# Four-layer residual graph network on 12500 nodes and 400000 edges

A Trainium2 kernel in raw Bass, and a series of changes to it. Each change is traced through the code, then its result is given.

Edges are cut into tiles of 128 and mapped to 3232 steps, each step pairing one tile with one block of 128 nodes; the loops take 202 trips of 16 steps, in four slots of four. In every layer GpSimd gathers source rows by index into `rows`, Tensor multiplies them, or messages made from them, with one-hot matrices, Vector builds those matrices and adds the results into `big`, and Scalar applies activations and copies; the sync engine loads step rows and edge attributes where a layer needs them and stores the node tables. The first layer is a software pipeline of lag 0 to 3 over slots, with a segmented running maximum in `L0E["scan"]`. Each stage's buffers come from an `ExitStack` that closes before the next stage allocates, so later stages reuse the same SBUF. Counting semaphores order the engines and the transfers: 16 for each transfer, 1 for each instruction or group of instructions.

## The inputs

The reference program's inputs, by name, type and shape:

~~~text
x: float32 [12500, 64]
src: int32 [400000]
dst: int32 [400000]
edge_attr_32: float32 [400000, 32]
L0_gnn_W1: float32 [128, 64]
L0_gnn_b1: float32 [64]
L0_gnn_W2: float32 [64, 64]
L0_gnn_b2: float32 [64]
L1_gnn_W1_l: float32 [64, 128]
L1_gnn_b1: float32 [128]
L1_gnn_W1_r: float32 [64, 128]
L1_gnn_W2_l: float32 [128, 64]
L1_gnn_b2: float32 [64]
L1_gnn_W2_r: float32 [128, 64]
L2_gnn_W1: float32 [96, 128]
L2_gnn_b1: float32 [128]
L2_gnn_W2: float32 [128, 64]
L2_gnn_b2: float32 [64]
L2_gnn_W3: float32 [128, 128]
L2_gnn_b3: float32 [128]
L2_gnn_W4: float32 [128, 64]
L2_gnn_b4: float32 [64]
~~~

## The kernel

This version passes the check below. Parts that the changes do not touch are left out, as marked.

~~~python
import numpy as np
import concourse.bass as bass
from concourse import mybir
from contextlib import ExitStack
F32 = mybir.dt.float32
BF16 = mybir.dt.bfloat16
I32 = mybir.dt.int32
I16 = mybir.dt.int16
ALU = mybir.AluOpType
ACT = mybir.ActivationFunctionType
AX = mybir.AxisListType.X
PART = 128
NODES, D = 12500, 64
EDGES, DE = 400000, 32
HID = 128
TILES = EDGES // PART
BLOCKS = -(-NODES // PART)
NODES_PAD = BLOCKS * PART
LAST_ROWS = NODES - (BLOCKS - 1) * PART
SLOT = 4
SLOTS = 4
UNROLL = SLOT * SLOTS
ITERS = -(-(TILES + BLOCKS - 1) // UNROLL)
STEPS = ITERS * UNROLL
SLOT_E = SLOT * PART
MAPPED = -(-STEPS // PART) * PART
MAP_CHUNKS = MAPPED // PART
STEP_COLS = MAPPED + UNROLL
NAT_P = 125
NAT_T = TILES // NAT_P
NAT_E = NAT_T * PART
CH = 7
CHUNKS = BLOCKS // CH
CH_N = CH * PART
BIG = 1.5e38
EPS = 1e-5
MAP_COLS = 416
MAP_MMS = MAPPED // MAP_COLS
def gnn_kernel(nc, A, out):
    ctx = ExitStack()
    with ctx:
        def sb(name, shape, dt=F32, stack=ctx):
            return stack.enter_context(nc.sbuf_tensor(name, shape, dt))
        def dram(name, shape, dt=F32):
            return nc.dram_tensor(name, shape, dt).ap()
        ctx.enter_context(nc.allow_non_contiguous_dma(reason="a few single words for each partition"))
        sems = {}
        def S(name):
            if name not in sems:
                sems[name] = ctx.enter_context(nc.semaphore(name))
            return sems[name]
        tile_table = dram("tile_table", (TILES, 4 * PART))
        tile_ends = dram("tile_ends", (2, TILES))
# ... lines 54 to 64 left out
        P_WORDS = (BLOCKS + 1) * 3 * D // 2
# ... lines 66 to 95 left out
        def acc(width):
            return big[:, 0:(BLOCKS + 1) * width].rearrange("p (g f) -> p g f", f=width)
        p_split = big[:, (BLOCKS + 1) * D:].bitcast(BF16).rearrange("p (g k f) -> p g k f", k=3, f=D)
        squares = big[:, 0:BLOCKS * D].rearrange("p (g f) -> p g f", f=D)
        ones_col = rows[:, 0, 0, D:D + 1]
        ps = ctx.enter_context(nc.psum_tensor("ps", [PART, 8, 512], F32))
        def stage(make):
            with ExitStack() as st:
                return make(lambda name, shape, dt=F32: sb(name, shape, dt, st))
        def map_bufs(a):
            return dict(raw=h_sb[:, :, :].rearrange("p g f -> p (g f)").bitcast(I32)[0:NAT_P, 0:NAT_E], cat=a("cat", [NAT_P, NAT_E + 2]),
                        ends=a("ends", [NAT_P, 2, NAT_T]), cols=a("cols", [PART, 8]), tri=a("tri", [PART, 2, PART]),
                        st_idx=a("st_idx", [PART, 2, MAP_CHUNKS], I32), cur=a("cur", [PART, 2, 1], I32),
                        got=a("got", [PART, 2, 4, PART]), rel=a("rel", [PART, 2, PART]), end=a("end", [PART, 2, PART]),
                        rel16=a("rel16", [PART, 2, PART], I16), mask16=a("mask16", [PART, 2, PART], BF16),
                        blk=a("blk", [PART, MAP_CHUNKS]))
        def l0_bufs(a):
            return dict(hc=a("hc0", [PART, CH, D]), hT=a("hT0", [D + 1, CH_N]), qst=a("qst", [PART, CH, D]),
                        pres=a("pres", [PART, CH, D]))
        def l0_loop_bufs(a):
            return dict(rel=a("rel_row", [PART, SLOTS, SLOT_E], I16), mask=a("mask_row", [D, SLOTS, SLOT_E], BF16),
                        ohT=a("ohT", [PART, SLOTS, SLOT_E], BF16), pre=a("pre", [D + 1, 2, SLOT_E]),
                        scan=a("scan", [D, 2, SLOT_E]), scanT=a("scanT", [PART, 2, SLOT, D]),
                        oh=a("oh0", [PART, 2, SLOT, PART]))
        def sum_bufs(a):
            return dict(oh=a("oh_sum", [PART, SLOTS, SLOT, PART]))
        def l1_bufs(a):
            return dict(cat=a("cat1", [PART, CH, 2 * D]), catT=a("catT", [PART, CH_N]), h1T=a("h1T", [PART, CH_N]),
                        zst=a("zst", [PART, CH, D]))
        def l2_pre_bufs(a):
            return dict(hc=a("hc2", [PART, CH, D]), hT=a("hT2", [D + 1, CH_N]), rst=a("rst", [PART, CH, HID]))
        def l2_loop_bufs(a):
            return dict(oh=a("oh2", [PART, SLOTS, SLOT, PART]), ea=a("ea", [DE, SLOTS, SLOT, PART]),
                        act=a("act2", [PART, 2, SLOT, HID]))
        def l2_post_bufs(a):
            return dict(m=a("m2", [PART, CH, HID]), hi=a("hi", [PART, CH, D + 1]), mT=a("mT", [PART, CH_N]),
                        hT=a("hTi", [D + 1, CH_N]), aT=a("aT", [D, CH_N]), gT=a("gT", [PART, CH_N]))
        MP, L0, L0E, SUM, L1, L2R, L2E, L2P = (stage(m) for m in (
            map_bufs, l0_bufs, l0_loop_bufs, sum_bufs, l1_bufs, l2_pre_bufs, l2_loop_bufs, l2_post_bufs))
        block = ctx.enter_context(nc.Block())
        SUM_LAYERS = {"l1a": (h1_table, D + 1), "l1b": (z_table, D), "l3": (h3_table, D)}
        def finish(sp):
            sp.wait_ge(S("result"), 1)
            sp.dma_start(out[0:(BLOCKS - 1) * PART, :].rearrange(blocked, p=PART), x_sb[:, 0:BLOCKS - 1, :]
                         ).then_inc(S("out_stored"), 16)
            sp.dma_start(out[(BLOCKS - 1) * PART:, :], x_sb[0:LAST_ROWS, BLOCKS - 1, :]).then_inc(S("out_stored"), 16)
            sp.wait_ge(S("out_stored"), 32)
        @block.sync
        def _(sp):
# ... lines 145 to 204 left out
            for b in range(2):
                sp.wait_ge(S(f"map_stored{b}"), 16 * MAP_CHUNKS)
            def edge_rows(i, s, first):
                n = i * SLOTS + s
                if not first:
                    sp.wait_ge(S("l0_ohT"), n - SLOTS + 1)
                v0 = i * UNROLL + s * SLOT
                sp.dma_start(L0E["rel"][:, s, :], step_rel[bass.ds(v0, SLOT), :].rearrange("v e -> (v e)").unsqueeze(0)
                             .to_broadcast([PART, SLOT_E])).then_inc(S(f"l0_rel{s}"), 16)
                if not first:
                    sp.wait_ge(S("l0_scan"), n - SLOTS + 1)
                sp.dma_start(L0E["mask"][:, s, :], step_mask[bass.ds(v0, SLOT), :].rearrange("v e -> (v e)").unsqueeze(0)
                             .to_broadcast([D, SLOT_E])).then_inc(S(f"l0_mask{s}"), 16)
            sp.wait_ge(S("q_stored"), 16 * CHUNKS)
            sp.wait_ge(S("l0_piece"), 4 * CHUNKS)
            for s in range(SLOTS):
                edge_rows(0, s, True)
            with sp.Fori(1, ITERS) as i:
                for s in range(SLOTS):
                    edge_rows(i, s, False)
            sp.wait_ge(S("l1a_h"), 1)
            sp.dma_start(h1_table.rearrange(blocked, p=PART), h_sb[:, :, :]).then_inc(S("l1a_table"), 16)
            with sp.Fori(0, CHUNKS) as c:
                sp.wait_ge(S("z_staged"), c + 1)
                sp.dma_start(z_table[bass.ds(c * CH_N, CH_N), :].rearrange(blocked, p=PART), L1["zst"][:, :, :]
                             ).then_inc(S("z_stored"), 16)
            with sp.Fori(0, CHUNKS) as c:
                sp.wait_ge(S("r_staged"), c + 1)
                sp.dma_start(r_table[bass.ds(c * CH_N, CH_N), :].rearrange(blocked, p=PART), L2R["rst"][:, :, :]
                             ).then_inc(S("r_stored"), 16)
            sp.dma_start(tile_row[:, 0:MAPPED], step_rows[0:1, :]).then_inc(S("tiles_back"), 16)
            sp.wait_ge(S("tiles_back"), 16)
            def attributes(i, s, first):
                _, tiles = nc.values_load_multi_w_load_instructions(
                    tile_row[:, bass.ds(i * UNROLL + s * SLOT, SLOT)], engines=[sp.engine], min_val=0, max_val=TILES - 1)
                if not first:
                    sp.wait_ge(S("l2_pre"), (i - 1) * SLOTS + s + 1)
                for k in range(SLOT):
                    sp.dma_start(L2E["ea"][:, s, k, :], A["edge_attr_T"][bass.ds(tiles[k], 1), :, :]
                                 .rearrange("o f e -> (o f) e")).then_inc(S(f"l2_ea{s}"), 16)
            sp.wait_ge(S("r_stored"), 16 * CHUNKS)
            for s in range(SLOTS):
                attributes(0, s, True)
            with sp.Fori(1, ITERS) as i:
                for s in range(SLOTS):
                    attributes(i, s, False)
            sp.wait_ge(S("l3_h"), 1)
            sp.dma_start(h3_table.rearrange(blocked, p=PART), h_sb[:, :, :]).then_inc(S("l3_table"), 16)
            finish(sp)
        @block.gpsimd
        def _(pool):
            nc.gpsimd.memset(x_sb[:, BLOCKS - 1, :], 0.0).then_inc(S("x_zeroed"), 1)
            nc.gpsimd.iota(iota_f[:, :], [[1, PART]], base=0, channel_multiplier=0,
                           allow_small_or_imprecise_dtypes=True).then_inc(S("iotas"), 1)
            nc.gpsimd.iota(iota_p[:, :], [[0, 1]], base=0, channel_multiplier=1,
                           allow_small_or_imprecise_dtypes=True).then_inc(S("iotas"), 1)
            pool.wait_ge(S("table_stored"), 16)
            with pool.Fori(0, MAP_CHUNKS // 2) as i:
                for b in range(2):
                    pool.wait_ge(S("map_idx"), 2 * i + b + 1)
                    pool.sem_inc(S("map_begun"), 1)
                    nc.gpsimd.indirect_dma_start(
                        out=MP["got"][:, b, :, :].rearrange("p k e -> p (k e)"), out_offset=None, in_=tile_table,
                        in_offset=bass.IndirectOffsetOnAxis(MP["cur"][:, b, :], 0)).then_inc(S(f"map_got{b}"), 16)
            def gathers(layer, table, width):
                with pool.Fori(0, ITERS) as i:
                    for s in range(SLOTS):
                        pool.wait_ge(S(f"{layer}_idx"), i * SLOTS + s + 1)
                        pool.sem_inc(S(f"{layer}_begun"), 1)
                        for k in range(SLOT):
                            nc.gpsimd.indirect_dma_start(
                                out=rows[:, s, k, 0:width], out_offset=None, in_=table,
                                in_offset=bass.IndirectOffsetOnAxis(idx[:, s, k:k + 1], 0)).then_inc(S(f"{layer}_rows{s}"), 16)
            pool.wait_ge(S("q_stored"), 16 * CHUNKS)
            gathers("l0", q_table, D)
            pool.wait_ge(S("l1a_table"), 16)
            gathers("l1a", h1_table, D)
            pool.wait_ge(S("z_stored"), 16 * CHUNKS)
            gathers("l1b", z_table, D)
            pool.wait_ge(S("r_stored"), 16 * CHUNKS)
            gathers("l2", r_table, HID)
            pool.wait_ge(S("l3_table"), 16)
            gathers("l3", h3_table, D)
        @block.scalar
        def _(act):
            def indices(layer, i, s):
                nc.scalar.copy(idx[:, s, :], src_st[:, bass.ds(i * UNROLL + s * SLOT, SLOT)]).then_inc(S(f"{layer}_idx"), 1)
            def standard_deviation(layer):
                act.wait_ge(S(f"{layer}_var"), 1)
                nc.scalar.activation(small[:, 2, :], small[:, 1, :], ACT.Sqrt, bias=eps_t[:, :],
                                     scale=1.0 / D).then_inc(S(f"{layer}_std"), 1)
            act.wait_ge(S("w_zeroed"), 1)
            with act.Fori(0, MAP_CHUNKS // 2) as i:
                for b in range(2):
                    c = i * 2 + b
                    act.wait_ge(S("map_turned"), c + 1)
# ... lines 301 to 312 left out
            def relu0(n, s, i):
                act.wait_ge(S("l0_pre"), n + 1)
                if not isinstance(n, int) or n >= 2:
                    act.wait_ge(S("l0_msg"), n - 1)
                nc.scalar.activation(L0E["pre"][0:D, s % 2, :], ps[0:D, s % 2, :], ACT.Relu).then_inc(S("l0_relu"), 1)
                indices("l0", i + 1, s)
            def turned0(m, s):
                act.wait_ge(S("l0_turn"), m + 1)
                if not isinstance(m, int) or m >= 2:
                    act.wait_ge(S("l0_ends"), m - 1)
                nc.scalar.copy(L0E["scanT"][:, s % 2, :, :],
                               ps[:, 4 + s % 2, 0:SLOT * D].rearrange("p (k f) -> p k f", f=D)
                               ).then_inc(S("l0_turned"), 1)
            for s in range(SLOTS):
                indices("l0", 0, s)
            for s in range(SLOTS):
                relu0(s, s, 0)
                if s >= 2:
                    turned0(s - 2, s)
            with act.Fori(1, ITERS) as i:
                for s in range(SLOTS):
                    relu0(i * SLOTS + s, s, i)
                    turned0(i * SLOTS + (s - 2), s)
            for m in range(ITERS * SLOTS - 2, ITERS * SLOTS):
                turned0(m, m % SLOTS)
            def sums(layer):
                for s in range(SLOTS):
                    indices(layer, 0, s)
                with act.Fori(0, ITERS) as i:
                    for s in range(SLOTS):
                        act.wait_ge(S(f"{layer}_sum"), i * SLOTS + s + 1)
                        indices(layer, i + 1, s)
            standard_deviation("l1a")
            sums("l1a")
            with act.Fori(0, CHUNKS) as c:
                act.wait_ge(S("l1_cat"), c + 1)
                nc.scalar.copy(L1["catT"][:, :], ps[:, 0:2, :].rearrange("p b f -> p (b f)")[:, 0:CH_N]).then_inc(S("l1_catT"), 1)
                act.wait_ge(S("l1_hid"), c + 1)
                for b in range(2):
                    ins = nc.scalar.activation(L1["h1T"][:, b * CH_N // 2:(b + 1) * CH_N // 2], ps[:, 2 + b, 0:CH_N // 2],
                                               ACT.Relu, bias=b1_col[:, :])
                ins.then_inc(S("l1_h1T"), 1)
                act.wait_ge(S("l1_zy"), c + 1)
                nc.scalar.copy(L1["zst"][:, :, :], ps[:, 4:6, :].rearrange("p b (g f) -> p (b g) f", f=2 * D)[:, 0:CH, 0:D]
                               ).then_inc(S("z_staged"), 1)
                act.wait_ge(S("z_stored"), c * 16 + 16)
            sums("l1b")
            standard_deviation("l2")
            with act.Fori(0, CHUNKS) as c:
                act.wait_ge(S("l2_hT"), c + 1)
                nc.scalar.copy(L2R["hT"][0:D, :], ps[0:D, 0:2, :].rearrange("p b f -> p (b f)")[:, 0:CH_N]).then_inc(S("l2_hT_out"), 1)
                act.wait_ge(S("l2_r"), c + 1)
                nc.scalar.copy(L2R["rst"][:, :, :], ps[:, 2:4, :].rearrange("p b (g f) -> p (b g) f", f=HID)[:, 0:CH, :]
                               ).then_inc(S("r_staged"), 1)
                act.wait_ge(S("r_stored"), c * 16 + 16)
            def relu2(n, s, i):
                act.wait_ge(S("l2_pre"), n + 1)
                if not isinstance(n, int) or n >= 2:
                    act.wait_ge(S("l2_sum"), n - 1)
                nc.scalar.activation(L2E["act"][:, s % 2, :, :].rearrange("p k f -> p (k f)"), ps[:, s % 2, :], ACT.Relu
                                     ).then_inc(S("l2_relu"), 1)
                indices("l2", i + 1, s)
            for s in range(SLOTS):
                indices("l2", 0, s)
            for s in range(SLOTS):
                relu2(s, s, 0)
            with act.Fori(1, ITERS) as i:
                for s in range(SLOTS):
                    relu2(i * SLOTS + s, s, i)
            with act.Fori(0, CHUNKS) as c:
                act.wait_ge(S("l2_mT"), c + 1)
                nc.scalar.copy(L2P["mT"][:, :], ps[:, 0:2, :].rearrange("p b f -> p (b f)")[:, 0:CH_N])
                nc.scalar.copy(L2P["hT"][:, :], ps[0:D + 1, 2:4, :].rearrange("p b f -> p (b f)")[:, 0:CH_N]).then_inc(S("l2_mT_out"), 1)
                act.wait_ge(S("l2_agg"), c + 1)
                nc.scalar.copy(L2P["aT"][:, :].rearrange("p (b f) -> p b f", b=2), ps[0:D, 4:6, 0:CH_N // 2]).then_inc(S("l2_aT"), 1)
                act.wait_ge(S("l2_g"), c + 1)
                nc.scalar.activation(L2P["gT"][:, :].rearrange("p (b f) -> p b f", b=2), ps[:, 6:8, 0:CH_N // 2], ACT.Relu,
                                     bias=b3_col[:, :]).then_inc(S("l2_gT"), 1)
            standard_deviation("l3")
            sums("l3")
        @block.vector
        def _(dve):
            chain = [0]
            def link(ins):
                chain[0] += 1
                ins.then_inc(S("dve_chain"), 1)
                dve.wait_ge(S("dve_chain"), chain[0])
            def broadcast(ap, shape):
                return ap.unsqueeze(len(shape) - 1).to_broadcast(shape)
            vec = nc.vector
            vec.memset(src_st[:, MAPPED:], 0)
            vec.memset(rel_st[:, MAPPED:], -1.0)
            vec.memset(end_st[:, MAPPED:], -1.0)
# ... lines 406 to 425 left out
            link(vec.tensor_copy(cat[:, 1:NAT_E + 1], MP["raw"]))
            dve.sem_inc(S("raw_used"), 1)
            here = cat[:, 1:NAT_E + 1]
            vec.tensor_copy(table[:, :, 1, :], tiled(here))
# ... lines 430 to 456 left out
            for m in range(MAP_MMS):
# ... lines 458 to 461 left out
                link(vec.tensor_scalar(block_row[:, cols], ps[0:1, 2 * (m % 2) + 1, 0:MAP_COLS], 1.0, float(BLOCKS),
                                       ALU.subtract, ALU.min))
                dve.sem_inc(S("steps_read"), 1)
            dve.sem_inc(S("steps_mapped"), 1)
            dve.wait_ge(S("steps_turned"), 16)
            link(vec.tensor_scalar(MP["blk"][:, :], MP["st_idx"][:, 1, :], float(PART), None, ALU.mult))
# ... lines 468 to 484 left out
            for b in range(2):
                map_chunk(0, b, True, False)
            with dve.Fori(1, MAP_CHUNKS // 2 - 1) as i:
                for b in range(2):
                    map_chunk(i, b, False, False)
            for b in range(2):
                map_chunk(MAP_CHUNKS // 2 - 1, b, False, True)
            def centred(layer):
                link(vec.tensor_reduce(small[:, 0, :], x_sb[:, :, :], AX, ALU.add))
                link(vec.tensor_scalar(small[:, 0, :], small[:, 0, :], 1.0 / D, None, ALU.mult))
                link(vec.tensor_tensor(h_sb[:, :, :], x_sb[:, :, :], broadcast(small[:, 0, :], [PART, BLOCKS, D]), ALU.subtract))
                link(vec.tensor_tensor(squares, h_sb[:, :, :], h_sb[:, :, :], ALU.mult))
                vec.tensor_reduce(small[:, 1, :], squares, AX, ALU.add).then_inc(S(f"{layer}_var"), 1)
                dve.wait_ge(S(f"{layer}_std"), 1)
                link(vec.reciprocal(small[:, 3, :], small[:, 2, :]))
            def normed(out_ap, g0, n):
                return vec.scalar_tensor_tensor(out_ap, h_sb[:, bass.ds(g0, n), :], 0.0,
                                                broadcast(small[:, 3, bass.ds(g0, n)], [PART, n, D]), ALU.max, ALU.mult)
            def clear(width):
                link(vec.memset(big[:, 0:(BLOCKS + 1) * width], 0.0))
            def blocks_of(i, s):
                _, got = nc.values_load_multi_w_load_instructions(
                    block_row[:, bass.ds(i * UNROLL + s * SLOT, SLOT)], engines=[dve.engine], min_val=0, max_val=BLOCKS)
                return got
            def one_hot(out_ap, source, i, s):
                v0 = i * UNROLL + s * SLOT
                return vec.tensor_tensor(out_ap, iota_f[:, :].unsqueeze(1).to_broadcast([PART, SLOT, PART]),
                                         source[:, bass.ds(v0, SLOT)].unsqueeze(2).to_broadcast([PART, SLOT, PART]), ALU.is_equal)
            def add_up(layer, width, i, s, bank, m):
                got = blocks_of(i, s)
                for k in range(SLOT):
                    target = acc(width)[:, bass.ds(got[k], 1), :].rearrange("p o f -> p (o f)")
                    vec.tensor_tensor(target, target, bank[:, k * width:(k + 1) * width], ALU.add).then_inc(S(f"{layer}_added"), 1)
                    dve.wait_ge(S(f"{layer}_added"), m * SLOT + k + 1)
# ... lines 519 to 541 left out
            link(vec.memset(L0E["scan"][:, :, :], -BIG))
            def ohT0(n, s, i):
                dve.wait_ge(S(f"l0_rel{s}"), i * 16 + 16)
                if not isinstance(n, int) or n >= SLOTS:
                    dve.wait_ge(S("l0_pre"), n - SLOTS + 1)
                vec.tensor_scalar(L0E["ohT"][:, s, :], L0E["rel"][:, s, :], iota_p[:, :], None, ALU.is_equal).then_inc(S("l0_ohT"), 1)
            def scan0(m, s, i):
                dve.wait_ge(S("l0_msg"), m + 1)
                dve.wait_ge(S(f"l0_mask{s}"), i * 16 + 16)
                if not isinstance(m, int) or m >= 2:
                    dve.wait_ge(S("l0_turn"), m - 1)
                if not isinstance(m, int) or m >= 1:
                    dve.wait_ge(S("l0_scan"), m)
                vec.tensor_tensor_scan(L0E["scan"][:, s % 2, :], L0E["mask"][:, s, :], ps[0:D, 2 + s % 2, :],
                                       L0E["scan"][:, (s + 1) % 2, SLOT_E - 1:SLOT_E], ALU.min, ALU.max).then_inc(S("l0_scan"), 1)
            def ends0(m, s, i):
                if not isinstance(m, int) or m >= 2:
                    dve.wait_ge(S("l0_ends"), m - 1)
                one_hot(L0E["oh"][:, s % 2, :, :], end_st, i, s).then_inc(S("l0_oh"), 1)
            def add0(m, s, i):
                dve.wait_ge(S("l0_ends"), m + 1)
                add_up("l0", D, i, s, ps[:, 6 + s % 2, :], m)
            def slot0(i, s, only=None):
                for lag, work in ((0, ohT0), (1, scan0), (2, ends0), (3, add0)):
                    sl, it = (s - lag) % SLOTS, i + (-1 if s < lag else 0)
                    m = i * SLOTS + (s - lag)
                    if isinstance(m, int) and not 0 <= m < ITERS * SLOTS:
                        continue
                    work(m, sl, it)
            for s in range(SLOTS):
                slot0(0, s)
            with dve.Fori(1, ITERS) as i:
                for s in range(SLOTS):
                    slot0(i, s)
            for s in range(3):
                slot0(ITERS, s)
            link(vec.tensor_tensor(x_sb[:, :, :], x_sb[:, :, :], acc(D)[:, 0:BLOCKS, :], ALU.add))
            def sums(layer, width):
                clear(width)
                for s in range(SLOTS):
                    one_hot(SUM["oh"][:, s, :, :], rel_st, 0, s).then_inc(S(f"{layer}_oh"), 1)
                with dve.Fori(0, ITERS) as i:
                    for s in range(SLOTS):
                        dve.wait_ge(S(f"{layer}_sum"), i * SLOTS + s + 1)
                        add_up(layer, width, i, s, ps[:, s, :], i * SLOTS + s)
                        one_hot(SUM["oh"][:, s, :, :], rel_st, i + 1, s).then_inc(S(f"{layer}_oh"), 1)
            centred("l1a")
            link(normed(h_sb[:, :, :], 0, BLOCKS))
            dve.sem_inc(S("l1a_h"), 1)
            sums("l1a", D + 1)
            sums1 = acc(D + 1)
            degrees = sums1[:, 0:BLOCKS, D:D + 1].rearrange("p g o -> p (g o)")
# ... lines 594 to 596 left out
            with dve.Fori(0, CHUNKS) as c:
                vec.tensor_tensor(L1["cat"][:, :, 0:D], sums1[:, bass.ds(c * CH, CH), 0:D],
                                  broadcast(deg_inv[:, bass.ds(c * CH, CH)], [PART, CH, D]), ALU.mult)
                vec.tensor_copy(L1["cat"][:, :, D:2 * D], h_sb[:, bass.ds(c * CH, CH), :]).then_inc(S("l1_nodes"), 1)
                dve.wait_ge(S("z_staged"), c + 1)
                vec.tensor_tensor(h_sb[:, bass.ds(c * CH, CH), :],
                                  ps[:, 4:6, :].rearrange("p b (g f) -> p (b g) f", f=2 * D)[:, 0:CH, D:2 * D],
                                  b2_row[:, :].unsqueeze(1).to_broadcast([PART, CH, D]), ALU.add).then_inc(S("l1_y"), 1)
                dve.wait_ge(S("l1_y"), c + 1)
            dve.wait_ge(S("z_stored"), 16 * CHUNKS)
            sums("l1b", D)
            link(vec.tensor_tensor(h_sb[:, :, :], h_sb[:, :, :], x_sb[:, :, :], ALU.add))
            link(vec.tensor_tensor(x_sb[:, :, :], acc(D)[:, 0:BLOCKS, :], broadcast(deg_inv[:, :], [PART, BLOCKS, D]), ALU.mult))
            link(vec.tensor_tensor(x_sb[:, :, :], x_sb[:, :, :], h_sb[:, :, :], ALU.add))
            centred("l2")
            link(normed(h_sb[:, :, :], 0, BLOCKS))
            vec.memset(L2R["hT"][D:D + 1, :], 1.0)
            with dve.Fori(0, CHUNKS) as c:
                vec.tensor_copy(L2R["hc"][:, :, :], h_sb[:, bass.ds(c * CH, CH), :]).then_inc(S("l2_h"), 1)
                dve.wait_ge(S("l2_hT"), c + 1)
            clear(HID)
            dve.wait_ge(S("r_staged"), CHUNKS)
            dve.wait_ge(S("r_stored"), 16 * CHUNKS)
            for s in range(SLOTS):
                one_hot(L2E["oh"][:, s, :, :], rel_st, 0, s).then_inc(S("l2_oh"), 1)
            with dve.Fori(0, ITERS) as i:
                for s in range(SLOTS):
                    dve.wait_ge(S("l2_sum"), i * SLOTS + s + 1)
                    add_up("l2", HID, i, s, ps[:, 2 + s % 2, :], i * SLOTS + s)
                    one_hot(L2E["oh"][:, s, :, :], rel_st, i + 1, s).then_inc(S("l2_oh"), 1)
            with dve.Fori(0, CHUNKS) as c:
                g = bass.ds(c * CH, CH)
                vec.tensor_tensor(L2P["m"][:, :, :], acc(HID)[:, g, :], broadcast(deg_inv[:, g], [PART, CH, HID]), ALU.mult)
                vec.tensor_copy(L2P["hi"][:, :, 0:D], h_sb[:, g, :])
                vec.tensor_copy(L2P["hi"][:, :, D:D + 1], has_edge[:, g].unsqueeze(2)).then_inc(S("l2_nodes"), 1)
                dve.wait_ge(S("l2_out"), c + 1)
                y = ps[:, 0, 0:CH * D].rearrange("p (g f) -> p g f", f=D)
                vec.tensor_tensor(x_sb[:, g, :], x_sb[:, g, :], y, ALU.add).then_inc(S("l2_x"), 1)
                dve.wait_ge(S("l2_x"), c + 1)
            link(vec.tensor_tensor(x_sb[:, :, :], x_sb[:, :, :], b4_row[:, :].unsqueeze(1).to_broadcast([PART, BLOCKS, D]), ALU.add))
            centred("l3")
            link(normed(h_sb[:, :, :], 0, BLOCKS))
            dve.sem_inc(S("l3_h"), 1)
            sums("l3", D)
            link(vec.tensor_tensor(x_sb[:, :, :], x_sb[:, :, :], acc(D)[:, 0:BLOCKS, :], ALU.add))
            dve.sem_inc(S("result"), 1)
        @block.tensor
        def _(pe):
            mm = nc.tensor.matmul
            pe.wait_ge(S("w_zeroed"), 1)
            pe.wait_ge(S("consts"), 1)
            pe.wait_ge(S("block_steps"), 1)
            mm(ps[:, 0, 0:1], MP["tri"][:, 0, :], MP["cols"][:, 4:5], start=True, stop=True).then_inc(S("block_begin"), 1)
            pe.wait_ge(S("block_shift"), 1)
            mm(ps[:, 0, 1:2], MP["tri"][:, 1, :], MP["cols"][:, 6:7], start=True, stop=True).then_inc(S("block_delta"), 1)
# ... lines 652 to 660 left out
            def map_chunk(i, b, first):
                pe.wait_ge(S("map_rows"), i * 2 + b + 1)
                if not first:
                    pe.wait_ge(S("map_done"), i * 2 + b - 1)
                for k, edges in enumerate((MP["got"][:, b, 0, :], MP["rel"][:, b, :], MP["end"][:, b, :])):
                    ins = nc.tensor.transpose(ps[:, b, k * PART:(k + 1) * PART], edges, ident[:, :])
                ins.then_inc(S("map_turned"), 1)
            for b in range(2):
                map_chunk(0, b, True)
            with pe.Fori(1, MAP_CHUNKS // 2) as i:
                for b in range(2):
                    map_chunk(i, b, False)
            pe.wait_ge(S("map_done"), MAP_CHUNKS)
            turned = lambda rows_, b0, k: ps[0:rows_, b0 + k // 4, (k % 4) * PART:(k % 4 + 1) * PART]
            with pe.Fori(0, CHUNKS) as c:
                pe.wait_ge(S("l0_h"), c + 1)
                pe.sem_inc(S("pe_begun"), 1)
                for k in range(CH):
                    ins = nc.tensor.transpose(turned(D, 0, k), L0["hc"][:, k, :], ident[:, :])
# ... lines 680 to 686 left out
            def pre0(n, s, i):
# ... lines 688 to 693 left out
                for k in range(SLOT):
                    target = ps[0:D, s % 2, k * PART:(k + 1) * PART]
                    ins = mm(target, rows[:, s, k, 0:D], ident[:, :], start=True, stop=False)
                    for piece in range(3):
                        ins = mm(target, p_split[:, bass.ds(got[k], 1), piece, :].rearrange("p o f -> p (o f)"),
                                 L0E["ohT"][:, s, k * PART:(k + 1) * PART], start=False, stop=piece == 2)
                ins.then_inc(S("l0_pre"), 1)
            def msg0(m, s, i):
                pe.wait_ge(S("l0_relu"), m + 1)
                if not isinstance(m, int) or m >= 2:
                    pe.wait_ge(S("l0_scan"), m - 1)
                mm(ps[0:D, 2 + s % 2, :], w_msg[:, :], L0E["pre"][:, s % 2, :], start=True, stop=True).then_inc(S("l0_msg"), 1)
            def turn0(m, s, i):
                pe.wait_ge(S("l0_scan"), m + 1)
                if not isinstance(m, int) or m >= 2:
                    pe.wait_ge(S("l0_turned"), m - 1)
                pe.sem_inc(S("pe_begun"), 1)
                for k in range(SLOT):
                    ins = nc.tensor.transpose(ps[:, 4 + s % 2, k * D:(k + 1) * D],
                                              L0E["scan"][:, s % 2, k * PART:(k + 1) * PART], ident[0:D, 0:D])
                ins.then_inc(S("l0_turn"), 1)
            def ends0(m, s, i):
                pe.wait_ge(S("l0_turned"), m + 1)
                pe.wait_ge(S("l0_oh"), m + 1)
                if not isinstance(m, int) or m >= 2:
                    pe.wait_ge(S("l0_added"), (m - 1) * SLOT)
                for k in range(SLOT):
                    ins = mm(ps[:, 6 + s % 2, k * D:(k + 1) * D], L0E["oh"][:, s % 2, k, :], L0E["scanT"][:, s % 2, k, :],
                             start=True, stop=True)
                ins.then_inc(S("l0_ends"), 1)
            def slot0(i, s):
                for lag, work in ((0, pre0), (1, msg0), (2, turn0), (3, ends0)):
                    sl, it = (s - lag) % SLOTS, i + (-1 if s < lag else 0)
                    m = i * SLOTS + (s - lag)
                    if isinstance(m, int) and not 0 <= m < ITERS * SLOTS:
                        continue
                    work(m, sl, it)
            for s in range(SLOTS):
                slot0(0, s)
            with pe.Fori(1, ITERS) as i:
                for s in range(SLOTS):
                    slot0(i, s)
            for s in range(3):
                slot0(ITERS, s)
            def sums(layer, width):
                with pe.Fori(0, ITERS) as i:
                    for s in range(SLOTS):
                        pe.wait_ge(S(f"{layer}_rows{s}"), i * (16 * SLOT) + 16 * SLOT)
                        pe.wait_ge(S(f"{layer}_oh"), i * SLOTS + s + 1)
                        for k in range(SLOT):
                            ins = mm(ps[:, s, k * width:(k + 1) * width], SUM["oh"][:, s, k, :], rows[:, s, k, 0:width],
                                     start=True, stop=True)
                        ins.then_inc(S(f"{layer}_sum"), 1)
            sums("l1a", D + 1)
            pe.wait_ge(S("l1a_added"), STEPS)
            with pe.Fori(0, CHUNKS) as c:
                pe.wait_ge(S("l1_nodes"), c + 1)
                for k in range(CH):
                    ins = nc.tensor.transpose(turned(PART, 0, k), L1["cat"][:, k, :], ident[:, :])
                ins.then_inc(S("l1_cat"), 1)
                pe.wait_ge(S("l1_catT"), c + 1)
                for b in range(2):
                    ins = mm(ps[:, 2 + b, 0:CH_N // 2], w1_cat[:, :], L1["catT"][:, b * CH_N // 2:(b + 1) * CH_N // 2],
                             start=True, stop=True)
                ins.then_inc(S("l1_hid"), 1)
                pe.wait_ge(S("l1_h1T"), c + 1)
                for k in range(CH):
                    ins = mm(turned(PART, 4, k), L1["h1T"][:, k * PART:(k + 1) * PART], w2_cat[:, :], start=True, stop=True)
                ins.then_inc(S("l1_zy"), 1)
            pe.wait_ge(S("z_staged"), CHUNKS)
            sums("l1b", D)
            pe.wait_ge(S("l1b_added"), STEPS)
            with pe.Fori(0, CHUNKS) as c:
                pe.wait_ge(S("l2_h"), c + 1)
                pe.sem_inc(S("pe_begun"), 1)
                for k in range(CH):
                    ins = nc.tensor.transpose(turned(D, 0, k), L2R["hc"][:, k, :], ident[:, :])
                ins.then_inc(S("l2_hT"), 1)
                pe.wait_ge(S("l2_hT_out"), c + 1)
                for k in range(CH):
                    ins = mm(turned(PART, 2, k), L2R["hT"][:, k * PART:(k + 1) * PART], w_r[:, :], start=True, stop=True)
                ins.then_inc(S("l2_r"), 1)
            pe.wait_ge(S("r_staged"), CHUNKS)
            def pre2(n, s, i):
                pe.wait_ge(S(f"l2_ea{s}"), i * (16 * SLOT) + 16 * SLOT)
                pe.wait_ge(S(f"l2_rows{s}"), i * (16 * SLOT) + 16 * SLOT)
                if not isinstance(n, int) or n >= 2:
                    pe.wait_ge(S("l2_relu"), n - 1)
                for k in range(SLOT):
                    ins = mm(ps[:, s % 2, k * HID:(k + 1) * HID], L2E["ea"][:, s, k, :], w_e[:, :], start=True, stop=False)
                    ins = mm(ps[:, s % 2, k * HID:(k + 1) * HID], ident[:, :], rows[:, s, k, :], start=False, stop=True)
                ins.then_inc(S("l2_pre"), 1)
            def sum2(m, s, i):
                pe.wait_ge(S("l2_relu"), m + 1)
                pe.wait_ge(S("l2_oh"), m + 1)
                if not isinstance(m, int) or m >= 2:
                    pe.wait_ge(S("l2_added"), (m - 1) * SLOT)
                for k in range(SLOT):
                    ins = mm(ps[:, 2 + s % 2, k * HID:(k + 1) * HID], L2E["oh"][:, s, k, :], L2E["act"][:, s % 2, k, :],
                             start=True, stop=True)
                ins.then_inc(S("l2_sum"), 1)
            def slot2(i, s):
                for lag, work in ((0, pre2), (1, sum2)):
                    sl, it = (s - lag) % SLOTS, i + (-1 if s < lag else 0)
                    m = i * SLOTS + (s - lag)
                    if isinstance(m, int) and not 0 <= m < ITERS * SLOTS:
                        continue
                    work(m, sl, it)
            for s in range(SLOTS):
                slot2(0, s)
            with pe.Fori(1, ITERS) as i:
                for s in range(SLOTS):
                    slot2(i, s)
            slot2(ITERS, 0)
            pe.wait_ge(S("l2_added"), STEPS)
            with pe.Fori(0, CHUNKS) as c:
# ... lines 810 to 816 left out
                for b in range(2):
                    half = slice(b * CH_N // 2, (b + 1) * CH_N // 2)
                    mm(ps[0:D, 4 + b, 0:CH_N // 2], w_agg[:, :], L2P["mT"][:, half], start=True, stop=False)
                    ins = mm(ps[0:D, 4 + b, 0:CH_N // 2], b_agg[:, :], L2P["hT"][:, half], start=False, stop=True)
                ins.then_inc(S("l2_agg"), 1)
                pe.wait_ge(S("l2_aT"), c + 1)
                for b in range(2):
                    half = slice(b * CH_N // 2, (b + 1) * CH_N // 2)
                    mm(ps[:, 6 + b, 0:CH_N // 2], w3_h[:, :], L2P["hT"][0:D, half], start=True, stop=False)
                    ins = mm(ps[:, 6 + b, 0:CH_N // 2], w3_a[:, :], L2P["aT"][:, half], start=False, stop=True)
                ins.then_inc(S("l2_g"), 1)
                pe.wait_ge(S("l2_gT"), c + 1)
                for k in range(CH):
                    ins = mm(ps[:, 0, k * D:(k + 1) * D], L2P["gT"][:, k * PART:(k + 1) * PART], w4[:, :], start=True, stop=True)
                ins.then_inc(S("l2_out"), 1)
            pe.wait_ge(S("l2_x"), CHUNKS)
            sums("l3", D)
_INS = ["x", "src", "dst", "L0_gnn_W1", "L0_gnn_b1", "L0_gnn_W2", "L0_gnn_b2", "L1_gnn_W1_l", "L1_gnn_b1", "L1_gnn_W1_r",
        "L1_gnn_W2_l", "L1_gnn_b2", "L1_gnn_W2_r", "L2_gnn_W1", "L2_gnn_b1", "L2_gnn_W2", "L2_gnn_b2", "L2_gnn_W3", "L2_gnn_b3",
        "L2_gnn_W4", "L2_gnn_b4"]
def kernel(**inputs):
    import concourse.bacc as bacc
    from concourse.bass_utils import run_bass_kernel_spmd
    nc = bacc.Bacc("TRN2", target_bir_lowering=False, num_devices=1)
    arrays = {name: np.ascontiguousarray(inputs[name]) for name in _INS}
    arrays["edge_attr_T"] = np.ascontiguousarray(
        np.asarray(inputs["edge_attr_32"]).reshape(TILES, PART, DE).transpose(0, 2, 1))
    aps = {name: nc.dram_tensor(name, a.shape, mybir.dt.from_np(a.dtype), kind="ExternalInput").ap()
           for name, a in arrays.items()}
    out = nc.dram_tensor("out", (NODES, D), F32, kind="ExternalOutput").ap()
    gnn_kernel(nc, aps, out)
    result = run_bass_kernel_spmd(nc, [arrays], core_ids=[0])
    return result.results[0]["out"]
~~~

## The check

Each version is built for the chip and then run in the instruction-level simulator with its race detector on. The run must end, and the outputs must be finite and agree with the reference within bounds. A version can fail by a data race (a PSUM bank conflict among them), a semaphore race, a deadlock, NaN or inf, wrong values, a read of memory that it has not written, or a refusal by the build. The simulator fills memory that was never written with NaN and refuses most reads of bytes that still belong to an earlier tile.

## Change 1, to the kernel above

~~~diff
--- before.py
+++ after.py
@@ -222,6 +222,7 @@
             with sp.Fori(1, ITERS) as i:
                 for s in range(SLOTS):
                     edge_rows(i, s, False)
+            edge_rows(ITERS, 0, False)
             sp.wait_ge(S("l1a_h"), 1)
             sp.dma_start(h1_table.rearrange(blocked, p=PART), h_sb[:, :, :]).then_inc(S("l1a_table"), 16)
             with sp.Fori(0, CHUNKS) as c:
@@ -562,12 +563,13 @@
                 dve.wait_ge(S("l0_ends"), m + 1)
                 add_up("l0", D, i, s, ps[:, 6 + s % 2, :], m)
             def slot0(i, s, only=None):
-                for lag, work in ((0, ohT0), (1, scan0), (2, ends0), (3, add0)):
-                    sl, it = (s - lag) % SLOTS, i + (-1 if s < lag else 0)
+                for lag, work in ((-1, ohT0), (1, scan0), (2, ends0), (3, add0)):
+                    sl, it = (s - lag) % SLOTS, i + (s - lag) // SLOTS
                     m = i * SLOTS + (s - lag)
                     if isinstance(m, int) and not 0 <= m < ITERS * SLOTS:
                         continue
                     work(m, sl, it)
+            ohT0(0, 0, 0)
             for s in range(SLOTS):
                 slot0(0, s)
             with dve.Fori(1, ITERS) as i:
@@ -575,6 +577,7 @@
                     slot0(i, s)
             for s in range(3):
                 slot0(ITERS, s)
+            dve.wait_ge(S("l0_mask0"), 16 * (ITERS + 1))
             link(vec.tensor_tensor(x_sb[:, :, :], x_sb[:, :, :], acc(D)[:, 0:BLOCKS, :], ALU.add))
             def sums(layer, width):
                 clear(width)
~~~

The change adds an `edge_rows(ITERS, 0, False)` load, issues `ohT0` one slot ahead of its former place, and makes Vector wait for `l0_mask0` before updating `x_sb`. Two things are to be checked: whether every `ohT0` call, including the last in the loop, has matching `l0_rel` and `l0_pre` counts that can arrive, and whether the extra transfers land before `L0E` memory is reused.

With lag -1, `slot0(i, s)` calls `ohT0` for group `i * SLOTS + s + 1`, a group being the four steps of one slot in one trip. `ohT0(0, 0, 0)` supplies group 0 and `slot0(0, s)` groups 1 to 4. In the loop, `i` runs from 1 to 201 and `m` is not a Python int, so the `continue` skips nothing and the last call is group 808, slot 0, `it` 202. Each group comes once, so count k of `l0_ohT` is group k - 1. Group 808 waits for `l0_rel0` at 3248 and `l0_pre` at 805. The added load is slot 0's 203rd, and 203 * 16 = 3248; its gate, `l0_ohT` at 805, is group 804. `l0_pre` at 805 is group 804 on Tensor. Both counts arrive.

The mask transfer needs `l0_scan` at 805, and Vector issues 808 scans before its new wait. The sync engine starts it before waiting on `l1a_h`, so `l0_mask0` reaches 3248. Vector makes the first later write, to `SUM["oh"]`, after seeing the full count of both semaphores. Both transfers have then landed.

Verdict: it passes the check.

Result: the version passed the check.

## Change 2, to the kernel above

~~~diff
--- before.py
+++ after.py
@@ -568,6 +568,7 @@
                     if isinstance(m, int) and not 0 <= m < ITERS * SLOTS:
                         continue
                     work(m, sl, it)
+            ohT0(0, 0, 0)
             for s in range(SLOTS):
                 slot0(0, s)
             with dve.Fori(1, ITERS) as i:
@@ -575,6 +576,7 @@
                     slot0(i, s)
             for s in range(3):
                 slot0(ITERS, s)
+            dve.wait_ge(S("l0_mask0"), 16 * (ITERS + 1))
             link(vec.tensor_tensor(x_sb[:, :, :], x_sb[:, :, :], acc(D)[:, 0:BLOCKS, :], ALU.add))
             def sums(layer, width):
                 clear(width)
~~~

The change calls `ohT0(0, 0, 0)` once before the first slots on Vector, leaving `slot0` as it was, and adds a wait for `l0_mask0` at `16 * (ITERS + 1)`. Two things are to be checked: whether each `l0_ohT` count still stands for the `ohT` slot its waiters take it for, and whether the loads issued by `edge_rows` bring `l0_mask0` to the awaited count.

`slot0(0, 0)` still starts with lag 0, which is `ohT0(0, 0, 0)`; lags 1 to 3 give negative `m` and are skipped. Vector therefore gets the same call twice in a row. Each waits for `l0_rel0` at 16 and writes `L0E["ohT"][:, 0, :]`. For `n` = 0 there is no wait on `l0_pre`, and Vector never waits on `l0_ohT`, so nothing orders the second write after the first one's completion. That is an unsynchronised write over a write.

Rewriting equal bytes would leave the same values, but the count also shifts: 1 on `l0_ohT` now comes before the second call has read `rel` slot 0. `edge_rows(1, 0, False)` waits for 1 and may overwrite that slot too early.

The loads of slot 0 bring `l0_mask0` to 202 * 16 = 3232, while the new wait asks for 3248. Vector would stop there for good, but that wait stands behind all 202 trips. The paired writes are Vector's first two `ohT` instructions, so the race is met first.

Verdict: it fails with a data race.

Result: the version failed with a data race.

~~~text
RaceCondition: Single-core race (core 0)
WRITE(ohT) without proper synchronization with prior op WRITE(ohT) which is DVE instruction #323, but this WRITE is only synchronized with DVE instructions through #322.
Prior Instruction I-1960 : DVE TensorScalarPtr wait:S[l0_rel0]>=16 out=[dt.bfloat16@ohT_set:[[2048, 128], [1, 512]]] in=[dt.int16@rel_row_set:[[2048, 128], [1, 512]], dt.float32@iota_p_set:[[1, 128], [1, 1]]] op0=AluOpType.is_equal reverse0=False op1=AluOpType.bypass reverse1=False apply_transpose=False is_tensor_scalar_addr=False is_scalar_tensor_tensor=False is_tensor_tensor_scan=False negate_second_output=False  update:S[l0_ohT]++1
[cut]
~~~

## Change 3, to the kernel above

~~~diff
--- before.py
+++ after.py
@@ -222,6 +222,7 @@
             with sp.Fori(1, ITERS) as i:
                 for s in range(SLOTS):
                     edge_rows(i, s, False)
+            edge_rows(ITERS, 0, False)
             sp.wait_ge(S("l1a_h"), 1)
             sp.dma_start(h1_table.rearrange(blocked, p=PART), h_sb[:, :, :]).then_inc(S("l1a_table"), 16)
             with sp.Fori(0, CHUNKS) as c:
~~~

The change makes the sync engine issue one more `edge_rows(ITERS, 0, False)` after its first-layer loop, loading slot 0 of `rel` and `mask` again. Two things are to be checked: whether the rows of `step_rel` and `step_mask` it reads exist and have been written, and whether both transfers are ordered before later writes to memory that `L0E` shares with other stages, such as `SUM["oh"]`.

The call has `v0` = 202 * 16 = 3232 and reads rows 3232 to 3235. The map covers `MAPPED` = 3328 steps, and the sync engine has waited for both `map_stored` semaphores at 16 * 26 before its first `edge_rows` call. Its gates, `l0_ohT` and `l0_scan` at 805, lie below the 808 increments each receives. The source rows are in place and the transfers start.

The `rel` transfer writes slot 0 and raises `l0_rel0` from 3232 to 3248. Vector's last wait on that semaphore is `ohT0` at `it` 201, for 201 * 16 + 16 = 3232. The sync engine does not wait for its own transfer either; it goes on to `l1a_h`. By the Trainium skill's DMA page, only the full completion count shows that data has landed.

`rel` opens its stage and `oh_sum` opens another, so both start at the same address: slot 0 of `rel`, 1024 bytes, lies under the first 2048 of `SUM["oh"]`. Vector's `one_hot` for slot 0 in `sums("l1a", D + 1)` writes there unordered with the transfer. The `mask` transfer is equally unawaited, but slot 0 of `SUM["oh"]` is written first.

Verdict: it fails with a data race.

Result: the version failed with a data race.

~~~text
RaceCondition: Single-core race (core 0)
WRITE(oh_sum) without proper synchronization with prior op WRITE(rel_row) that updates l0_rel0 to 3248, but this WRITE only waited on l0_rel0 >= 3232. The prior op is SDMA packets on HWDGE queue of SP (qSPDynamicHW) engines 0,1,2,3,4,5,6,7,8,9,10,11,12,13,14,15 (#1715 on engine 0).
Prior Instruction I-210 :  SP DMACopy wait:S[l0_ohT]>=805 out=[dt.int16@rel_row_set:[[2048, 128], [1, 512]]] in=[dt.int16@step_rel_set+413696:[[0, 128], [1, 512]]] queue=qSPDynamicHW mode=Copy oob_is_err=True cce_op=AluOpType.bypass single_packet=False ant_dge_precooked=True  update:S[l0_rel0]+=16
[cut]
~~~
